# A change to a kernel

A Trainium2 kernel in raw Bass. Each change is traced through the code before it is run; then its result is given, and at the end why.

## The inputs

The reference program's inputs, by name, type and shape:

~~~text
x: float32 [4, 256, 128]
ctx_1024: float32 [4, 512, 128]
g_xattn: float32 [1]
g_ffn: float32 [1]
L0_xattn_Wq: float32 [1024, 128]
L0_xattn_bq: float32 [1024]
L0_xattn_Wk: float32 [1024, 128]
L0_xattn_bk: float32 [1024]
L0_xattn_Wv: float32 [1024, 128]
L0_xattn_bv: float32 [1024]
L0_xattn_Wo: float32 [128, 1024]
L0_xattn_bo: float32 [128]
L0_ffn_router_w: float32 [8, 128]
L0_ffn_w_gate: float32 [8, 128, 256]
L0_ffn_w_up: float32 [8, 128, 256]
L0_ffn_w_down: float32 [8, 256, 128]
L0_ffn_sw_gate: float32 [128, 256]
L0_ffn_sw_up: float32 [128, 256]
L0_ffn_sw_down: float32 [256, 128]
L0_ffn_gate_w: float32 [1, 128]
~~~

## The kernel

This version passes the check below. Parts that the changes do not touch are left out, as marked.

~~~python
from contextlib import ExitStack
import concourse.bass as bass
from concourse import mybir
P = 128
ALU = mybir.AluOpType
ACT = mybir.ActivationFunctionType
AX = mybir.AxisListType
F32 = mybir.dt.float32
F16 = mybir.dt.float16
BF16 = mybir.dt.bfloat16
ACT_SCALE = 4.0
W_SCALE = 16.0
PROJ_SCALE = ACT_SCALE * W_SCALE
ROW_SCALE = 2048.0
EPS = 1e-5
NEVER = 4.0
def flamingo_block(nc, xs, ctxT, small, wqkv, woT, bo, wffn, out):
    T, E = xs.shape
    HP = wqkv.shape[1]
    NB = 4
    L = T // NB
    S = ctxT.shape[1] // NB
    D = 64
    NT = T // P
    KT = S // P
    QT = L // P
    NE = wffn.shape[0]
    NR = NE - 1
    FT = 2
    UN = 2 * NB
    EXP_SCALE = 1.0 / (8.0 * PROJ_SCALE * PROJ_SCALE)
    HALF = T // 2
    assert E == P and L == 256 and S == 512 and T == 1024 and HP == 8 and NE == 9
    with ExitStack() as ctx:
        def sb(name, shape, dt):
            return ctx.enter_context(nc.sbuf_tensor(name, shape, dt))
        def sem(name):
            return ctx.enter_context(nc.semaphore(name))
        x_in = sb("x_in", [P, NT, P], F32)
# ... lines 40 to 48 left out
        wo = sb("wo", [P, HP, P], F32)
# ... lines 50 to 54 left out
        bias_v = cols[:, 2 + 2 * HP:2 + 3 * HP]
        router = cols[:, 2 + 3 * HP:2 + 3 * HP + NE]
        bias_pair = sb("bias_pair", [P, 2, 2], F32)
        bo_row = sb("bo_row", [1, P], F32)
        tanh_g = sb("tanh_g", [P, 2], F32)
        attn_gate = sb("attn_gate", [P, 1], F32)
        q_hi = sb("q_hi", [P, T], F16)
        q_lo = sb("q_lo", [P, T], F16)
        k_hi = sb("k_hi", [P, NB * S], F16)
        k_lo = sb("k_lo", [P, NB * S], F16)
        k_both = sb("k_both", [P, 2, 2, NB * S], F16)
        k_row = sb("k_row", [P, 2, 2, NB * S], F16)
        q_twice = sb("q_twice", [P, 2, 2, T], F16)
        q_row = sb("q_row", [P, 2, 2, T], F16)
        v_sb = sb("v_sb", [P, 2, NB * KT, P], F32)
# ... lines 70 to 75 left out
        ones = sb("ones", [P, P], F32)
# ... lines 77 to 94 left out
        bias_out = sb("bias_out", [P, P], F32)
# ... lines 96 to 110 left out
        bvw = v_sb[:, 1, 0:HP, :]
# ... lines 112 to 117 left out
        banks = [ctx.enter_context(nc.psum_tensor(f"bank{i}", [P, 512], F32)) for i in range(8)]
        near = [banks[0], banks[1]]
        score = [banks[2], banks[3]]
        outs = [banks[4], banks[5]]
        misc = [banks[6], banks[7]]
# ... lines 123 to 130 left out
        summed stored tanh_done gate_ready mid_start router_hi_done""".split()
        s = {n: sem(n) for n in names}
        block = ctx.enter_context(nc.Block())
        GROUP = {(1, 0): 0, (1, 1): 1, (2, 0): 2, (2, 1): 3, (3, 0): 4, (3, 1): 5, (4, 0): 6, (5, 0): 7,
                 (6, 0): 8, (7, 0): 9}
        FIRST_ORDER = (2, 0, 3, 4, 5, 1, 6, 7, 8, 9)
        def loop_pairs(eng, body):
            body(0, 0, True, False)
            with eng.Fori(0, (HP - 2) // 2) as i:
                body(2 * i + 1, 1, False, False)
                body(2 * i + 2, 0, False, False)
            body(HP - 1, 1, False, True)
        GU_BANKS = ((banks[2], banks[4]), (banks[3], banks[5]), (banks[0], banks[1]))
        GU_SLOT = ((0, 1, 2, 1), (0, 2, 1, 2))
        GU_BACK = (4, 3, 3, 2)
# ... lines 146 to 153 left out
        def _(sp):
            xv = xs.rearrange("(t p) e -> p t e", p=P)
            def load_x(h):
                sp.dma_start(x_in[:, 4 * h:4 * h + 4, :], xv[:, 4 * h:4 * h + 4, :]).then_inc(s[f"x{h}_loaded"], 16)
            def load_ctx(n):
                sp.dma_start(ctx32[:, n * S:(n + 1) * S], ctxT[:, n * S:(n + 1) * S]).then_inc(s[f"ctx{n}_loaded"], 16)
# ... lines 160 to 163 left out
            for n in range(1, NB):
                load_ctx(n)
            sp.dma_start(wo[:, :, :], woT.rearrange("(h p) e -> p h e", p=P)).then_inc(s["wo_loaded"], 16)
            sp.dma_start(bo_row[:, :], bo).then_inc(s["bo_loaded"], 16)
            sp.dma_start(w_qkv[:, 1:HP, :], wqkv[:, 1:HP, :]).then_inc(s["w_rest_loaded"], 16)
            for e in range(2):
                sp.dma_start(wf[:, e, :], wffn[e]).then_inc(s[f"wf{e}_loaded"], 16)
            sp.wait_ge(s["lo_done"], 2)
            for h in range(2):
                rows = slice(D * h, D * h + D)
                for half in (slice(0, D), slice(D, P)):
                    sp.dma_start(k_both[half, 0, h, 0:S], (k_hi if half.start == 0 else k_lo)[rows, 0:S]).then_inc(s[f"start_near{h}"], 16)
                    sp.dma_start(q_twice[half, 0, h, 0:HALF], q_hi[rows, 0:HALF]).then_inc(s[f"start_near{h}"], 16)
                sp.dma_start(k_row[0:D, 0, h, 0:S], k_hi[rows, 0:S]).then_inc(s[f"start_row{h}"], 16)
                sp.dma_start(q_row[0:D, 0, h, 0:HALF], q_lo[rows, 0:HALF]).then_inc(s[f"start_row{h}"], 16)
            sp.wait_ge(s["lo_done"], 5)
            for h in range(2):
                rows = slice(D * h, D * h + D)
                sp.dma_start(k_both[0:D, 0, h, S:], k_hi[rows, S:]).then_inc(s[f"k{h}_moved"], 16)
                sp.dma_start(k_both[D:P, 0, h, S:], k_lo[rows, S:]).then_inc(s[f"k{h}_moved"], 16)
                sp.dma_start(k_row[0:D, 0, h, S:], k_hi[rows, S:]).then_inc(s["row_moved"], 16)
            sp.wait_ge(s["lo_done"], 6)
            for h in range(2):
                rows = slice(D * h, D * h + D)
                sp.dma_start(q_twice[0:D, 0, h, HALF:], q_hi[rows, HALF:]).then_inc(s["q_moved"], 16)
                sp.dma_start(q_twice[D:P, 0, h, HALF:], q_hi[rows, HALF:]).then_inc(s["q_moved"], 16)
                sp.dma_start(q_row[0:D, 0, h, HALF:], q_lo[rows, HALF:]).then_inc(s["q_moved"], 16)
            def move(hp1, par1, first):
                sp.wait_ge(s["lo_done"], 6 * hp1 + 2)
                if not first:
                    sp.wait_ge(s["scores_done"], 16 * hp1 - 16)
                for h in range(2):
                    rows = slice(D * h, D * h + D)
                    sp.dma_start(q_twice[0:D, par1, h, :], q_hi[rows, :]).then_inc(s["q_moved"], 16)
                    sp.dma_start(q_twice[D:P, par1, h, :], q_hi[rows, :]).then_inc(s["q_moved"], 16)
                    sp.dma_start(q_row[0:D, par1, h, :], q_lo[rows, :]).then_inc(s["q_moved"], 16)
# ... lines 200 to 211 left out
            def load_expert(e, par):
                sp.wait_ge(s["wf_done"], 2 * e - 2)
                sp.dma_start(wf[:, par:par + 1, :], wffn[bass.ds(e, 1)].rearrange("e p f -> p e f")).then_inc(s[f"wf{par}_loaded"], 16)
# ... lines 215 to 224 left out
        def _(pool):
            pool.memset(ident[:, :], 0.0).then_inc(s["pool_step"], 1)
            pool.memset(neg_ident[:, :], 0.0).then_inc(s["pool_step"], 1)
            pool.wait_ge(s["pool_step"], 2)
            pool.affine_select(out=ident[:, :], in_=ident[:, :], compare_op=ALU.not_equal, fill=1.0, base=0,
                               pattern=[[-1, P]], channel_multiplier=1).then_inc(s["consts"], 1)
            pool.affine_select(out=neg_ident[:, :], in_=neg_ident[:, :], compare_op=ALU.not_equal,
                               fill=-1.0 / ROW_SCALE, base=0, pattern=[[-1, P]], channel_multiplier=1).then_inc(s["consts"], 1)
            pool.memset(max_cols[:, :, :, :], 0.0).then_inc(s["consts"], 1)
            pool.memset(ones16[:, :], 1.0)
            pool.memset(ones[:, :], 1.0).then_inc(s["consts"], 1)
            for par in range(2):
                pool.wait_ge(s["consts"], 4 + 2 * par)
                pool.memset(q_row[D:P, par, :, :].bitcast(F32), 0.0).then_inc(s["consts"], 1)
                pool.wait_ge(s["consts"], 5 + 2 * par)
                pool.memset(k_row[D:P, par, :, :].bitcast(F32), 0.0).then_inc(s["pool_step"], 1)
                pool.wait_ge(s["pool_step"], 3 + par)
                pool.memset(k_row[D:D + 1, par, :, :], ROW_SCALE).then_inc(s["consts"], 1)
            pool.wait_ge(s["consts"], 8)
            for e in range(NR):
                last = pool.memset(order_e[:, e:e + 1], float(NR - e))
            last.then_inc(s["consts"], 1)
            def low_sums(m, n):
                pool.wait_ge(s["sum_hi_done"], m + 1)
                slots = slice(n % 2 * 2, n % 2 * 2 + 2)
                pool.tensor_tensor(sum_lo[:, slots, :], prob_sum[:, slots, :], sum_hi[:, slots, :],
                                  ALU.subtract).then_inc(s["sum_lo_done"], 1)
            def low_o(m, hp, n):
                pool.wait_ge(s["oT_hi_done"], m + 1)
                pool.tensor_tensor(oT_lo[:, bass.ds(hp, 1), n * L:(n + 1) * L], o_norm[:, n % 2:n % 2 + 1, :],
                                   oT_hi[:, bass.ds(hp, 1), n * L:(n + 1) * L], ALU.subtract).then_inc(s["oT_done"], 1)
            def body(hp, par, first, last):
                for u in range(UN):
                    U, n, slot = hp * UN + u, u // 2, (u // 2) % 2 * 2 + u % 2
                    if u % 2 == 1 and (not first or n >= 1):
                        low_sums(4 * hp + n - 1, (n - 1) % 2)
                    if not first or u >= 1:
                        pool.wait_ge(s["sums_done"], U)
                    pool.wait_ge(s["probs_done"], 2 * U + 2)
                    pool.tensor_tensor(part_sum[:, :], probs[:, slot, 0:2 * L], probs[:, slot, 2 * L:4 * L],
                                       ALU.add).then_inc(s["sums_half"], 1)
                    pool.wait_ge(s["sums_half"], U + 1)
                    if u % 2 == 0 and (not first or n >= 2):
                        pool.wait_ge(s["sum_lo_done"], 4 * hp + n - 1)
                    pool.tensor_tensor(prob_sum[:, slot, :], part_sum[:, 0:L], part_sum[:, L:2 * L],
                                       ALU.add).then_inc(s["sums_done"], 1)
                    if u % 2 == 1:
                        if n >= 2:
                            low_o(4 * hp + n - 2, hp, n - 2)
                        elif not first:
                            low_o(4 * hp + n - 2, hp - 1, n + 2)
# ... lines 276 to 286 left out
        def _(act):
# ... lines 288 to 291 left out
            def split_w(hp, par):
                act.activation(w_hi[:, par:par + 1, :], w_qkv[:, bass.ds(hp, 1), :], ACT.Copy,
                               scale=W_SCALE).then_inc(s["w_hi_done"], 1)
            def rstd_guess(half, at):
                act.wait_ge(s["stats_done"], at + 1)
                act.activation(ln_var[:, 4 * half:4 * half + 4], mean_var[:, 4 * half:4 * half + 4, 1], ACT.Ln,
                               bias=eps_col[:, 0:1]).then_inc(s["ln_half"], 1)
                act.wait_ge(s["ln_half"], at + 1)
                act.activation(rstd0[:, 4 * half:4 * half + 4], ln_var[:, 4 * half:4 * half + 4], ACT.Exp,
                               scale=-0.5).then_inc(s["var_ready"], 1)
            def high_x(half, at):
                act.wait_ge(s["transposed"], at + 1)
                act.activation(xT_hi[:, half * HALF:(half + 1) * HALF], (outs if at < 2 else misc)[half][:, :],
                               ACT.Copy).then_inc(s["xT_hi_done"], 1)
            def high_ctx(n):
                act.wait_ge(s[f"ctx{n}_loaded"], 16)
                act.activation(ctx_hi[:, n * S:(n + 1) * S], ctx32[:, n * S:(n + 1) * S], ACT.Copy,
                               scale=ACT_SCALE).then_inc(s["ctx_hi_done"], 1)
            def evacuate(hp1, par1, j, g, first):
                act.wait_ge(s["projected"], 10 * hp1 + j + 1)
                if j == 0:
                    act.wait_ge(s["bias_done"], hp1 + 1)
                if g < 2:
                    if g == 0 and not first:
                        act.wait_ge(s["q_moved"], 96 * hp1)
                    act.activation(q_hi[:, g * 512:(g + 1) * 512], misc[j % 2][:, :], ACT.Identity,
                                   bias=bias_pair[:, par1, 0:1]).then_inc(s["hi_done"], 1)
                elif g < 6:
                    if g == 2 and not first:
                        act.wait_ge(s["k0_moved"], 32 * hp1)
                        act.wait_ge(s["k1_moved"], 32 * hp1)
                        act.wait_ge(s["row_moved"], 32 * hp1)
                    act.activation(k_hi[:, (g - 2) * 512:(g - 1) * 512], misc[j % 2][:, :], ACT.Identity,
                                   bias=bias_pair[:, par1, 1:2]).then_inc(s["hi_done"], 1)
                else:
                    act.activation(v_sb[:, par1, (g - 6) * KT:(g - 5) * KT, :], misc[j % 2][:, :].rearrange("p (a b) -> p a b", a=KT),
                                   ACT.Copy).then_inc(s["v_done"], 1)
            def place_shift(U, u, par, qt):
                act.wait_ge(s["shift_made"], 2 * U + qt + 1)
                at = u // 2 * L + qt * P
                act.activation(q_row[D:D + 1, par, u % 2, at:at + P], near[qt][D:D + 1, 0:P],
                               ACT.Copy).then_inc(s["shift_done"], 1)
            def reciprocal_guess(m, n, first=False):
                if not first:
                    act.wait_ge(s["psum_read"], m)
                act.wait_ge(s["pv_done"], m + 1)
                act.activation(ln_den[:, :], outs[n % 2][:, L:2 * L], ACT.Ln).then_inc(s["ln_done"], 1)
                act.wait_ge(s["ln_done"], m + 1)
                act.activation(rec_den[:, :], ln_den[:, :], ACT.Exp, scale=-1.0).then_inc(s["rec_done"], 1)
            def high_o(m, hp, n):
                act.wait_ge(s["div_done"], m + 1)
                act.activation(oT_hi[:, bass.ds(hp, 1), n * L:(n + 1) * L], o_norm[:, n % 2:n % 2 + 1, :],
                               ACT.Copy).then_inc(s["oT_hi_done"], 1)
            act.wait_ge(s["w_first_loaded"], 16)
            split_w(0, 0)
            rstd_guess(0, 0)
            high_ctx(0)
            rstd_guess(1, 1)
            evacuate(0, 0, 0, 2, True)
            high_x(0, 0)
            high_ctx(1)
            evacuate(0, 0, 1, 0, True)
            high_ctx(2)
            high_ctx(3)
            high_x(1, 1)
            for j in range(2, 9):
                evacuate(0, 0, j, FIRST_ORDER[j], True)
            act.wait_ge(s["consts"], 5)
            place_shift(0, 0, 0, 0)
            place_shift(0, 0, 0, 1)
            evacuate(0, 0, 9, 9, True)
            def split_gate_up(e, par):
                act.wait_ge(s[f"wf{par}_loaded"], 8 * (e - par) + 16)
                act.activation(wf_hi[:, par, 0:512], wf[:, par, 0:512], ACT.Copy, scale=W_SCALE).then_inc(s["wf_hi_done"], 1)
            def split_down(par):
                act.activation(wf_hi[:, par, 512:768], wf[:, par, 512:768], ACT.Copy, scale=W_SCALE).then_inc(s["wf_hi_done"], 1)
            def high_sums(m, n):
                act.wait_ge(s["sums_done"], 2 * m + 2)
                slots = slice(n % 2 * 2, n % 2 * 2 + 2)
                act.activation(sum_hi[:, slots, :], prob_sum[:, slots, :], ACT.Copy).then_inc(s["sum_hi_done"], 1)
            def body(hp, par, first, last):
                for u in range(UN):
                    U, n, h = hp * UN + u, u // 2, u % 2
                    slot = n % 2 * 2 + h
                    if u == UN - 1 and first:
                        act.wait_ge(s["consts"], 7)
                    if u == 0 and not last:
                        if first:
                            act.wait_ge(s["w_rest_loaded"], 16)
                        split_w(hp + 1, 1 - par)
                    if first and u == 2:
                        act.wait_ge(s["wo_loaded"], 16)
                        act.activation(wo_hi[:, :, :], wo[:, :, :], ACT.Copy, scale=W_SCALE).then_inc(s["wo_hi_done"], 1)
                        act.activation(router_hi[:, :], router, ACT.Copy, scale=W_SCALE).then_inc(s["router_hi_done"], 1)
                    if last and u == 2:
                        act.wait_ge(s["k0_moved"], 32 * HP)
                        act.wait_ge(s["k1_moved"], 32 * HP)
                        act.wait_ge(s["row_moved"], 32 * HP)
                        for e in range(2):
                            split_gate_up(e, e)
                            split_down(e)
                    for half in range(2):
                        if u < UN - 1:
                            place_shift(U + 1, u + 1, par, half)
                        elif not last:
                            place_shift(U + 1, 0, 1 - par, half)
                        act.wait_ge(s["scores_done"], 2 * U + half + 1)
                        if half == 0 and (not first or n >= 2):
                            act.wait_ge(s["values_done"], 4 * hp + n - 1)
                        act.activation(probs[:, slot, half * 512:(half + 1) * 512], score[half][:, :], ACT.Exp,
                                       scale=EXP_SCALE).then_inc(s["probs_done"], 1)
                        if not last and (u, half) in GROUP:
                            evacuate(hp + 1, 1 - par, GROUP[u, half], GROUP[u, half], False)
                        if (h, half) == (1, 0) and (not first or n >= 1):
                            high_sums(4 * hp + n - 1, (n - 1) % 2)
                        if not first or n >= 2:
                            if (h, half) == (0, 1):
                                reciprocal_guess(4 * hp + n - 2, n % 2, first and n == 2)
                        if (h, half) == (0, 0):
                            if n >= 3:
                                high_o(4 * hp + n - 3, hp, n - 3)
                            elif not first:
                                high_o(4 * hp + n - 3, hp - 1, n + 1)
# ... lines 415 to 429 left out
            def expert(e, par, first, last):
                for c in range(4):
                    C = 4 * e + c
# ... lines 433 to 458 left out
        def _(dve):
            dve.memset(eps_col[:, :], EPS)
            def layer_stats(src, tiles, at):
                for t in tiles:
                    dve.bn_stats(stats[:, t, :], src[:, t, :]).then_inc(s["stats_half"], 1)
                for j, t in enumerate(tiles):
                    dve.wait_ge(s["stats_half"], at + j + 1)
                    last = dve.bn_aggr(mean_var[:, t, :], stats[:, t, :])
                return last
            def layer_norm(src, half, at):
                hs = slice(4 * half, 4 * half + 4)
                step = 3 * at
                dve.wait_ge(s["var_ready"], at + 1)
                dve.wait_ge(s["stats_done"], at + 1)
                dve.scalar_tensor_tensor(newton[:, hs], mean_var[:, hs, 1], EPS, rstd0[:, hs], ALU.add,
                                         ALU.mult).then_inc(s["rstd_done"], 1)
                dve.wait_ge(s["rstd_done"], step + 1)
                dve.scalar_tensor_tensor(newton2[:, hs], newton[:, hs], -0.5 * ACT_SCALE, rstd0[:, hs], ALU.mult,
                                         ALU.mult).then_inc(s["rstd_done"], 1)
                dve.wait_ge(s["rstd_done"], step + 2)
                dve.scalar_tensor_tensor(rstd[:, hs], newton2[:, hs], 1.5 * ACT_SCALE, rstd0[:, hs], ALU.add,
                                         ALU.mult).then_inc(s["rstd_done"], 1)
                dve.wait_ge(s["rstd_done"], step + 3)
                for t in range(4 * half, 4 * half + 4):
                    dve.tensor_scalar(x_norm[:, t, :], src[:, t, :], mean_var[:, t, 0:1], rstd[:, t:t + 1],
                                      ALU.subtract, ALU.mult).then_inc(s["normed"], 1)
            def low_x(half, at):
                dve.wait_ge(s["xT_hi_done"], at + 1)
                dve.tensor_tensor(xT_lo[:, half * HALF:(half + 1) * HALF], (outs if at < 2 else misc)[half][:, :],
                                  xT_hi[:, half * HALF:(half + 1) * HALF], ALU.subtract).then_inc(s["xT_done"], 1)
            def low_w(hp, par):
                dve.tensor_scalar(bias_pair[:, par:par + 1, :], bias_qk[:, bass.ds(hp, 1), :], PROJ_SCALE, None,
                                  ALU.mult).then_inc(s["bias_done"], 1)
                dve.wait_ge(s["w_hi_done"], hp + 1)
                dve.scalar_tensor_tensor(w_lo[:, par:par + 1, :], w_qkv[:, bass.ds(hp, 1), :], W_SCALE,
                                         w_hi[:, par:par + 1, :], ALU.mult, ALU.subtract).then_inc(s["w_done"], 1)
            def low_ctx(n):
                dve.wait_ge(s["ctx_hi_done"], n + 1)
                dve.scalar_tensor_tensor(ctx_lo[:, n * S:(n + 1) * S], ctx32[:, n * S:(n + 1) * S], ACT_SCALE,
                                         ctx_hi[:, n * S:(n + 1) * S], ALU.mult, ALU.subtract).then_inc(s["ctx_done"], 1)
            def low_part(hp1, par1, j, g):
                dve.wait_ge(s["hi_done"], 6 * hp1 + j + 1)
                if j == 0:
                    dve.wait_ge(s["bias_done"], hp1 + 1)
                if g < 2:
                    lo, hi, b, at = q_lo, q_hi, bias_pair[:, par1, 0:1], g * 512
                else:
                    lo, hi, b, at = k_lo, k_hi, bias_pair[:, par1, 1:2], (g - 2) * 512
                dve.scalar_tensor_tensor(lo[:, at:at + 512], misc[j % 2][:, :], b, hi[:, at:at + 512],
                                         ALU.add, ALU.subtract).then_inc(s["lo_done"], 1)
            def take_max(U, u, qt, first):
                dve.wait_ge(s["near_done"], 2 * U + qt + 1)
                if not first:
                    dve.wait_ge(s["shift_made"], 2 * U + qt - 3)
                dve.tensor_reduce(max_cols[:, u % 2, qt, D:D + 1], near[qt][:, :], AX.X, ALU.max).then_inc(s["max_done"], 1)
            def divide(m, n, first=False):
                if not first:
                    dve.wait_ge(s["div_done"], m)
                dve.wait_ge(s["rec_done"], m + 1)
                dve.tensor_tensor(den_rec[:, :], outs[n % 2][:, L:2 * L], rec_den[:, :], ALU.mult).then_inc(s["div_half"], 1)
                dve.tensor_tensor(o_rec[:, :], outs[n % 2][:, 0:L], rec_den[:, :], ALU.mult).then_inc(s["psum_read"], 1)
                dve.wait_ge(s["div_half"], m + 1)
                dve.wait_ge(s["psum_read"], m + 1)
                dve.scalar_tensor_tensor(o_norm[:, n % 2, :], den_rec[:, :], -2.0, o_rec[:, :], ALU.add,
                                         ALU.mult).then_inc(s["div_done"], 1)
            def low_gate_up(e, par):
                dve.wait_ge(s["wf_hi_done"], 2 * e + 1)
                dve.scalar_tensor_tensor(wf_lo[:, par, 0:512], wf[:, par, 0:512], W_SCALE, wf_hi[:, par, 0:512],
                                         ALU.mult, ALU.subtract).then_inc(s["wf_done"], 1)
            def low_down(e, par):
                dve.wait_ge(s["wf_hi_done"], 2 * e + 2)
                dve.scalar_tensor_tensor(wf_lo[:, par, 512:768], wf[:, par, 512:768], W_SCALE, wf_hi[:, par, 512:768],
                                         ALU.mult, ALU.subtract).then_inc(s["wf_done"], 1)
            dve.wait_ge(s["x0_loaded"], 16)
            layer_stats(x_in, range(0, 4), 0).then_inc(s["stats_done"], 1)
            dve.wait_ge(s["cols_loaded"], 16)
            low_w(0, 0)
            low_ctx(0)
            layer_norm(x_in, 0, 0)
            dve.wait_ge(s["x1_loaded"], 16)
            layer_stats(x_in, range(4, 8), 4).then_inc(s["stats_done"], 1)
            low_part(0, 0, 0, FIRST_ORDER[0])
            low_x(0, 0)
            low_ctx(1)
            layer_norm(x_in, 1, 1)
            low_part(0, 0, 1, FIRST_ORDER[1])
            low_ctx(2)
            low_ctx(3)
            low_x(1, 1)
            for j in range(2, 6):
                low_part(0, 0, j, FIRST_ORDER[j])
            dve.wait_ge(s["wo_loaded"], 16)
            dve.wait_ge(s["bo_loaded"], 16)
            dve.scalar_tensor_tensor(bvw, wo[:, :, :], W_SCALE, bias_v.unsqueeze(2).broadcast_to([P, HP, P]),
                                     ALU.mult, ALU.mult).then_inc(s["bias_prod"], 1)
            dve.tensor_scalar(bo_row[:, :], bo_row[:, :], W_SCALE, None, ALU.mult).then_inc(s["bias_prod"], 1)
            dve.wait_ge(s["consts"], 4)
            for i in range(4):
                take_max(i // 2, i // 2, i % 2, True)
            dve.wait_ge(s["bias_sum"], 1)
            dve.tensor_scalar(bias_out[:, :], outs[0][:, 0:P], 1.0 / W_SCALE, None, ALU.mult).then_inc(s["bias_out_done"], 1)
            def body(hp, par, first, last):
                for u in range(UN):
                    U, n, h = hp * UN + u, u // 2, u % 2
                    if u == 0 and not last:
                        low_w(hp + 1, 1 - par)
                    if first and u == 1:
                        dve.wait_ge(s["tanh_done"], 1)
                        dve.wait_ge(s["bias_out_done"], 1)
                        dve.tensor_scalar(attn_gate[:, :], tanh_g[:, 0:1], -1.0 / (PROJ_SCALE * W_SCALE), None,
                                          ALU.mult).then_inc(s["gate_ready"], 1)
                        dve.scalar_tensor_tensor(x_mid[:, :, :], bias_out[:, :].unsqueeze(1).broadcast_to([P, NT, P]),
                                                 tanh_g[:, 0:1], x_in[:, :, :], ALU.mult, ALU.add).then_inc(s["mid_start"], 1)
                    if first and u == 4:
                        dve.wait_ge(s["wo_hi_done"], 1)
                        dve.scalar_tensor_tensor(wo_lo[:, :, :], wo[:, :, :], W_SCALE, wo_hi[:, :, :], ALU.mult,
                                                 ALU.subtract).then_inc(s["wo_done"], 1)
                        dve.wait_ge(s["router_hi_done"], 1)
                        dve.scalar_tensor_tensor(router_lo[:, :], router, W_SCALE, router_hi[:, :], ALU.mult,
                                                 ALU.subtract).then_inc(s["router_done"], 1)
                    if last and u == 4:
                        for e in range(2):
                            low_gate_up(e, e)
                            low_down(e, e)
                    for half in range(2):
                        if not (last and u >= UN - 2):
                            take_max(U + 2, u, half, False)
                        if not last and GROUP.get((u, half), 9) < 6:
                            low_part(hp + 1, 1 - par, GROUP[u, half], GROUP[u, half])
                        if (h, half) == (1, 0) and (not first or n >= 2):
                            if not first:
                                dve.wait_ge(s["oT_done"], 4 * hp + n - 3)
                            divide(4 * hp + n - 2, n % 2, first and n == 2)
# ... lines 592 to 616 left out
            def link(ins):
                count[0] += 1
                ins.then_inc(s["route"], 1)
                dve.wait_ge(s["route"], count[0])
            def over_experts(col):
                return col[:, :].unsqueeze(2).broadcast_to([P, NT, NR])
# ... lines 623 to 634 left out
            def pick(dst, src):
                link(dve.tensor_reduce(r_m[:, :], src[:, :, :], AX.X, ALU.max))
                link(dve.tensor_tensor(r_a[:, :, :], src[:, :, :], over_experts(r_m), ALU.is_ge))
                link(dve.tensor_tensor(r_b[:, :, :], r_a[:, :, :], order, ALU.mult))
                link(dve.tensor_reduce(r_s[:, :], r_b[:, :, :], AX.X, ALU.max))
                link(dve.tensor_tensor(dst[:, :, :], r_b[:, :, :], over_experts(r_s), ALU.is_equal))
            def route_first():
                dve.wait_ge(s["consts"], 9)
                pick(first_e, prob_e)
                link(dve.scalar_tensor_tensor(r_c[:, :, :], first_e[:, :, :], -NEVER, prob_e[:, :, :], ALU.mult, ALU.add))
            def route_second():
                pick(r_a, r_c)
                link(dve.tensor_tensor(r_b[:, :, :], r_a[:, :, :], first_e[:, :, :], ALU.add))
                link(dve.tensor_tensor(mix[:, :, 0:NR], r_b[:, :, :], prob_e[:, :, :], ALU.mult))
            def route_gate():
                link(dve.tensor_scalar(r_s[:, :], gate_e[:, :], 1.0, None, ALU.add))
                link(dve.reciprocal(mix[:, :, NR], r_s[:, :]))
                dve.tensor_scalar(mix[:, :, :], mix[:, :, :], tanh_g[:, 1:2], 1.0 / (PROJ_SCALE * W_SCALE), ALU.mult,
                                  ALU.mult).then_inc(s["mix_done"], 1)
            def combine(at, e, yb):
                dve.wait_ge(s["down_done"], at + 1)
                for t in range(4):
                    last = dve.scalar_tensor_tensor(x_mid[:, 4 * yb + t, :], misc[yb][:, t * P:(t + 1) * P],
# ... lines 658 to 660 left out
            def expert(e, par, first, last):
                second = isinstance(e, int) and e == 1
                for c in range(4):
                    C = 4 * e + c
# ... lines 665 to 695 left out
        def _(pe):
            def three(out_ap, lhs_hi, lhs_lo, rhs_hi, rhs_lo, start=True, stop=True):
                pe.matmul(out_ap, lhs_hi, rhs_hi, start=start, stop=False)
                pe.matmul(out_ap, lhs_hi, rhs_lo, start=False, stop=False)
                return pe.matmul(out_ap, lhs_lo, rhs_hi, start=False, stop=stop)
            def turn_x(half, at):
                for j in range(4):
                    pe.wait_ge(s["normed"], 4 * at + j + 1)
                    last = pe.transpose((outs if at < 2 else misc)[half][:, j * P:(j + 1) * P], x_norm[:, 4 * half + j, :], ident[:, :])
                last.then_inc(s["transposed"], 1)
            def project(hp1, par1, j, g, first):
                if j == 0:
                    pe.wait_ge(s["w_done"], hp1 + 1)
                if j >= 8:
                    pe.wait_ge(s["v_done"], 4 * hp1 + j - 7)
                elif j >= 2:
                    pe.wait_ge(s["lo_done"], 6 * hp1 + j - 1)
                elif not first:
                    pe.wait_ge(s["v_done"], 4 * hp1 + j - 1)
                out_ap = misc[j % 2]
                if g < 2:
                    cols = slice(g * 512, (g + 1) * 512)
                    last = three(out_ap[:, :], w_hi[:, par1, 0:P], w_lo[:, par1, 0:P], xT_hi[:, cols], xT_lo[:, cols])
                elif g < 6:
                    if first:
                        pe.wait_ge(s["ctx_done"], g - 1)
                    cols = slice((g - 2) * 512, (g - 1) * 512)
                    last = three(out_ap[:, :], w_hi[:, par1, P:2 * P], w_lo[:, par1, P:2 * P], ctx_hi[:, cols], ctx_lo[:, cols])
                else:
                    for kt in range(KT):
                        cols = slice(((g - 6) * KT + kt) * P, ((g - 6) * KT + kt + 1) * P)
                        last = three(out_ap[:, kt * P:(kt + 1) * P], ctx_hi[:, cols], ctx_lo[:, cols],
                                     w_hi[:, par1, 2 * P:3 * P], w_lo[:, par1, 2 * P:3 * P])
                last.then_inc(s["projected"], 1)
            def near_scores(u, par, qt):
                n, h = u // 2, u % 2
                cols = slice(n * L + qt * P, n * L + (qt + 1) * P)
                pe.matmul(near[qt][:, :], q_twice[:, par, h, cols], k_both[:, par, h, n * S:(n + 1) * S],
                          start=True, stop=True).then_inc(s["near_done"], 1)
            def turn_max(U, u, qt):
                pe.wait_ge(s["max_done"], 2 * U + qt + 1)
                pe.matmul(near[qt][:, 0:P], max_cols[:, u % 2, qt, :], neg_ident[:, :], start=True,
                          stop=True).then_inc(s["shift_made"], 1)
            def scores(U, u, par, half):
                n, h = u // 2, u % 2
                qs = slice(n * L, (n + 1) * L)
                for j in range(2):
                    kt = 2 * half + j
                    ks = slice(n * S + kt * P, n * S + (kt + 1) * P)
                    pe.matmul(score[half][:, j * L:(j + 1) * L], k_both[:, par, h, ks], q_twice[:, par, h, qs],
                              start=True, stop=False)
                    last = pe.matmul(score[half][:, j * L:(j + 1) * L], k_row[:, par, h, ks], q_row[:, par, h, qs],
                                     start=False, stop=True)
                last.then_inc(s["scores_done"], 1)
            def weigh_values(m, n, vpar, kt, guard):
                bank = outs[n % 2]
                if kt == 0:
                    pe.wait_ge(s["probs_done"], 4 * m + 4)
                    pe.wait_ge(s["v_done"], m + 1)
                    if guard:
                        pe.wait_ge(s["psum_read"], m - 1)
                for h in range(2):
                    last = pe.matmul(bank[D * h:D * h + D, 0:L], v_sb[:, vpar, n * KT + kt, D * h:D * h + D],
                                     probs[:, n % 2 * 2 + h, kt * L:(kt + 1) * L], start=(kt == 0), stop=(kt == 3))
                if kt == 3:
                    last.then_inc(s["values_done"], 1)
            def sum_probs(m, n):
# ... lines 763 to 767 left out
                pe.wait_ge(s["sum_lo_done"], m + 1)
                for h in range(2):
                    last = pe.matmul(bank[D * h:D * h + D, L:2 * L], ones16[:, :], sum_lo[:, n % 2 * 2 + h, :],
                                     start=False, stop=True)
                last.then_inc(s["pv_done"], 1)
            pe.wait_ge(s["consts"], 1)
            project(0, 0, 0, FIRST_ORDER[0], True)
            turn_x(0, 0)
            pe.wait_ge(s["xT_done"], 1)
            project(0, 0, 1, FIRST_ORDER[1], True)
            turn_x(1, 1)
            for j in range(2, 8):
                if FIRST_ORDER[j] == 1:
                    pe.wait_ge(s["xT_done"], 2)
                project(0, 0, j, FIRST_ORDER[j], True)
            pe.wait_ge(s["consts"], 6)
            pe.wait_ge(s["bias_prod"], 2)
            for hp in range(HP):
                pe.matmul(outs[0][:, 0:P], ones[:, :], bvw[:, hp, :], start=(hp == 0), stop=False)
            pe.matmul(outs[0][:, 0:P], ones[0:1, :], bo_row[:, :], start=False, stop=True).then_inc(s["bias_sum"], 1)
            project(0, 0, 8, FIRST_ORDER[8], True)
            pe.wait_ge(s["start_near0"], 64)
            for qt in range(QT):
                near_scores(0, 0, qt)
            project(0, 0, 9, FIRST_ORDER[9], True)
            pe.wait_ge(s["start_near1"], 64)
            for qt in range(QT):
                turn_max(0, 0, qt)
                pe.wait_ge(s["shift_done"], qt + 1)
                near_scores(1, 0, qt)
            turn_max(1, 1, 0)
            def body(hp, par, first, last):
                for u in range(UN):
                    U, n, h = hp * UN + u, u // 2, u % 2
                    for half in range(2):
                        if half == 0:
                            pe.wait_ge(s["shift_done"], 2 * U + 2)
                        if not first or u >= 1:
                            pe.wait_ge(s["probs_done"], 2 * U + half - 1)
                        if half == 0 and (u == 0 and not first or first and u == 2):
                            pe.wait_ge(s["row_moved"], 32 * hp + 32)
                        if first and u < 2 and half == 0:
                            pe.wait_ge(s[f"start_row{u}"], 32)
                        scores(U, u, par, half)
                        if not last and (u, half) in GROUP:
                            project(hp + 1, 1 - par, GROUP[u, half], GROUP[u, half], False)
                        if n >= 1:
                            if first and n == 1 and (h, half) == (0, 0):
                                pe.wait_ge(s["bias_out_done"], 1)
                            weigh_values(4 * hp + n - 1, n - 1, par, 2 * h + half, not first or n >= 3)
                        elif not first:
                            weigh_values(4 * hp + n - 1, NB - 1, 1 - par, 2 * h + half, True)
                        if (h, half) == (0, 1) and (not first or n >= 2):
                            sum_probs(4 * hp + n - 2, n % 2)
                        if not (last and u >= UN - 2):
                            pe.wait_ge(s["shift_done"], 2 * U + half + 3)
                            if u == UN - 2 and half == 0:
                                if first:
                                    pe.wait_ge(s["consts"], 8)
                                pe.wait_ge(s["q_moved"], 96 * hp + 192)
                                pe.wait_ge(s["k0_moved"], 32 * hp + 64)
                            if u == UN - 1 and half == 0:
                                pe.wait_ge(s["k1_moved"], 32 * hp + 64)
                            if first and half == 0:
                                if u < 2:
                                    pe.wait_ge(s[f"k{u}_moved"], 32)
                                if u == 2:
                                    pe.wait_ge(s["q_moved"], 96)
                            near_scores((u + 2) % UN, par if u < UN - 2 else 1 - par, half)
                        if half == 0:
                            if not (last and u == UN - 1):
                                turn_max(U + 1, (u + 1) % UN, 1)
                        elif not (last and u >= UN - 2):
                            turn_max(U + 2, (u + 2) % UN, 0)
# ... lines 842 to 919 left out
def kernel(x, ctx_1024, g_xattn, g_ffn, L0_xattn_Wq, L0_xattn_bq, L0_xattn_Wk, L0_xattn_bk, L0_xattn_Wv,
# ... lines 921 to 936 left out
    data = {
        "xs": x.reshape(B * Lq, Em),
        "ctxT": c.reshape(-1, Em).T,
        "small": np.concatenate([
            np.broadcast_to(a(g_xattn).reshape(1, 1), (128, 1)), np.broadcast_to(a(g_ffn).reshape(1, 1), (128, 1)),
            np.stack([a(L0_xattn_bq).reshape(pairs, 128).T, a(L0_xattn_bk).reshape(pairs, 128).T], axis=2).reshape(128, -1),
# ... lines 943 to 950 left out
    for name, value in data.items():
        value = np.ascontiguousarray(value)
        arrays[name] = value
        args[name] = nc.dram_tensor(name, value.shape, mb.dt.from_np(value.dtype), kind="ExternalInput").ap()
    y = nc.dram_tensor("y", (B * Lq, Em), mb.dt.float32, kind="ExternalOutput").ap()
# ... lines 956 to 959 left out
~~~

## The check

Each version is built for the chip and then run in the instruction-level simulator with its race detector on. The run must end, and the outputs must be finite and agree with the reference within bounds. A version can fail by a data race, a semaphore race, a deadlock, NaN or inf, wrong values, a read of memory that it has not written, or a refusal by the build. The simulator fills memory that was never written with NaN and refuses most reads of bytes that still belong to an earlier tile.

## Change 1, to the kernel above

~~~diff
--- before.py
+++ after.py
@@ -134,6 +134,8 @@
         GROUP = {(1, 0): 0, (1, 1): 1, (2, 0): 2, (2, 1): 3, (3, 0): 4, (3, 1): 5, (4, 0): 6, (5, 0): 7,
                  (6, 0): 8, (7, 0): 9}
         FIRST_ORDER = (2, 0, 3, 4, 5, 1, 6, 7, 8, 9)
+        def group_bank(j, first):
+            return (misc + score)[j % 4] if first else misc[j % 2]
         def loop_pairs(eng, body):
             body(0, 0, True, False)
             with eng.Fori(0, (HP - 2) // 2) as i:
@@ -168,11 +170,14 @@
             sp.dma_start(w_qkv[:, 1:HP, :], wqkv[:, 1:HP, :]).then_inc(s["w_rest_loaded"], 16)
             for e in range(2):
                 sp.dma_start(wf[:, e, :], wffn[e]).then_inc(s[f"wf{e}_loaded"], 16)
-            sp.wait_ge(s["lo_done"], 2)
+            sp.wait_ge(s["lo_done"], 1)
             for h in range(2):
                 rows = slice(D * h, D * h + D)
+                sp.dma_start(k_both[0:D, 0, h, 0:S], k_hi[rows, 0:S]).then_inc(s[f"start_near{h}"], 16)
+                sp.dma_start(k_both[D:P, 0, h, 0:S], k_lo[rows, 0:S]).then_inc(s[f"start_near{h}"], 16)
+                if h == 0:
+                    sp.wait_ge(s["lo_done"], 2)
                 for half in (slice(0, D), slice(D, P)):
-                    sp.dma_start(k_both[half, 0, h, 0:S], (k_hi if half.start == 0 else k_lo)[rows, 0:S]).then_inc(s[f"start_near{h}"], 16)
                     sp.dma_start(q_twice[half, 0, h, 0:HALF], q_hi[rows, 0:HALF]).then_inc(s[f"start_near{h}"], 16)
                 sp.dma_start(k_row[0:D, 0, h, 0:S], k_hi[rows, 0:S]).then_inc(s[f"start_row{h}"], 16)
                 sp.dma_start(q_row[0:D, 0, h, 0:HALF], q_lo[rows, 0:HALF]).then_inc(s[f"start_row{h}"], 16)
@@ -233,17 +238,19 @@
             pool.memset(max_cols[:, :, :, :], 0.0).then_inc(s["consts"], 1)
             pool.memset(ones16[:, :], 1.0)
             pool.memset(ones[:, :], 1.0).then_inc(s["consts"], 1)
+            pool.wait_ge(s["consts"], 4)
             for par in range(2):
-                pool.wait_ge(s["consts"], 4 + 2 * par)
-                pool.memset(q_row[D:P, par, :, :].bitcast(F32), 0.0).then_inc(s["consts"], 1)
-                pool.wait_ge(s["consts"], 5 + 2 * par)
-                pool.memset(k_row[D:P, par, :, :].bitcast(F32), 0.0).then_inc(s["pool_step"], 1)
-                pool.wait_ge(s["pool_step"], 3 + par)
                 pool.memset(k_row[D:D + 1, par, :, :], ROW_SCALE).then_inc(s["consts"], 1)
-            pool.wait_ge(s["consts"], 8)
+            pool.wait_ge(s["consts"], 6)
             for e in range(NR):
                 last = pool.memset(order_e[:, e:e + 1], float(NR - e))
             last.then_inc(s["consts"], 1)
+            pool.wait_ge(s["wo_loaded"], 16)
+            pool.wait_ge(s["cols_loaded"], 16)
+            pool.tensor_tensor(bvw, wo[:, :, :], bias_v.unsqueeze(2).broadcast_to([P, HP, P]), ALU.mult).then_inc(s["bias_prod"], 1)
+            for step, m in enumerate((HP // 2, HP // 4, HP // 8)):
+                pool.wait_ge(s["bias_prod"], step + 1)
+                pool.tensor_tensor(bvw[:, 0:m, :], bvw[:, 0:m, :], bvw[:, m:2 * m, :], ALU.add).then_inc(s["bias_prod"], 1)
             def low_sums(m, n):
                 pool.wait_ge(s["sum_hi_done"], m + 1)
                 slots = slice(n % 2 * 2, n % 2 * 2 + 2)
@@ -314,17 +321,17 @@
                 if g < 2:
                     if g == 0 and not first:
                         act.wait_ge(s["q_moved"], 96 * hp1)
-                    act.activation(q_hi[:, g * 512:(g + 1) * 512], misc[j % 2][:, :], ACT.Identity,
+                    act.activation(q_hi[:, g * 512:(g + 1) * 512], group_bank(j, first)[:, :], ACT.Identity,
                                    bias=bias_pair[:, par1, 0:1]).then_inc(s["hi_done"], 1)
                 elif g < 6:
                     if g == 2 and not first:
                         act.wait_ge(s["k0_moved"], 32 * hp1)
                         act.wait_ge(s["k1_moved"], 32 * hp1)
                         act.wait_ge(s["row_moved"], 32 * hp1)
-                    act.activation(k_hi[:, (g - 2) * 512:(g - 1) * 512], misc[j % 2][:, :], ACT.Identity,
+                    act.activation(k_hi[:, (g - 2) * 512:(g - 1) * 512], group_bank(j, first)[:, :], ACT.Identity,
                                    bias=bias_pair[:, par1, 1:2]).then_inc(s["hi_done"], 1)
                 else:
-                    act.activation(v_sb[:, par1, (g - 6) * KT:(g - 5) * KT, :], misc[j % 2][:, :].rearrange("p (a b) -> p a b", a=KT),
+                    act.activation(v_sb[:, par1, (g - 6) * KT:(g - 5) * KT, :], group_bank(j, first)[:, :].rearrange("p (a b) -> p a b", a=KT),
                                    ACT.Copy).then_inc(s["v_done"], 1)
             def place_shift(U, u, par, qt):
                 act.wait_ge(s["shift_made"], 2 * U + qt + 1)
@@ -342,21 +349,22 @@
                 act.wait_ge(s["div_done"], m + 1)
                 act.activation(oT_hi[:, bass.ds(hp, 1), n * L:(n + 1) * L], o_norm[:, n % 2:n % 2 + 1, :],
                                ACT.Copy).then_inc(s["oT_hi_done"], 1)
+            rstd_guess(0, 0)
             act.wait_ge(s["w_first_loaded"], 16)
             split_w(0, 0)
-            rstd_guess(0, 0)
             high_ctx(0)
+            high_x(0, 0)
+            evacuate(0, 0, 0, FIRST_ORDER[0], True)
+            evacuate(0, 0, 1, FIRST_ORDER[1], True)
+            high_ctx(1)
             rstd_guess(1, 1)
-            evacuate(0, 0, 0, 2, True)
-            high_x(0, 0)
-            high_ctx(1)
-            evacuate(0, 0, 1, 0, True)
             high_ctx(2)
+            evacuate(0, 0, 2, FIRST_ORDER[2], True)
             high_ctx(3)
+            evacuate(0, 0, 3, FIRST_ORDER[3], True)
             high_x(1, 1)
-            for j in range(2, 9):
+            for j in range(4, 9):
                 evacuate(0, 0, j, FIRST_ORDER[j], True)
-            act.wait_ge(s["consts"], 5)
             place_shift(0, 0, 0, 0)
             place_shift(0, 0, 0, 1)
             evacuate(0, 0, 9, 9, True)
@@ -373,8 +381,6 @@
                 for u in range(UN):
                     U, n, h = hp * UN + u, u // 2, u % 2
                     slot = n % 2 * 2 + h
-                    if u == UN - 1 and first:
-                        act.wait_ge(s["consts"], 7)
                     if u == 0 and not last:
                         if first:
                             act.wait_ge(s["w_rest_loaded"], 16)
@@ -496,7 +502,7 @@
                 dve.wait_ge(s["ctx_hi_done"], n + 1)
                 dve.scalar_tensor_tensor(ctx_lo[:, n * S:(n + 1) * S], ctx32[:, n * S:(n + 1) * S], ACT_SCALE,
                                          ctx_hi[:, n * S:(n + 1) * S], ALU.mult, ALU.subtract).then_inc(s["ctx_done"], 1)
-            def low_part(hp1, par1, j, g):
+            def low_part(hp1, par1, j, g, first=False):
                 dve.wait_ge(s["hi_done"], 6 * hp1 + j + 1)
                 if j == 0:
                     dve.wait_ge(s["bias_done"], hp1 + 1)
@@ -504,7 +510,7 @@
                     lo, hi, b, at = q_lo, q_hi, bias_pair[:, par1, 0:1], g * 512
                 else:
                     lo, hi, b, at = k_lo, k_hi, bias_pair[:, par1, 1:2], (g - 2) * 512
-                dve.scalar_tensor_tensor(lo[:, at:at + 512], misc[j % 2][:, :], b, hi[:, at:at + 512],
+                dve.scalar_tensor_tensor(lo[:, at:at + 512], group_bank(j, first)[:, :], b, hi[:, at:at + 512],
                                          ALU.add, ALU.subtract).then_inc(s["lo_done"], 1)
             def take_max(U, u, qt, first):
                 dve.wait_ge(s["near_done"], 2 * U + qt + 1)
@@ -531,32 +537,29 @@
                                          ALU.mult, ALU.subtract).then_inc(s["wf_done"], 1)
             dve.wait_ge(s["x0_loaded"], 16)
             layer_stats(x_in, range(0, 4), 0).then_inc(s["stats_done"], 1)
+            layer_norm(x_in, 0, 0)
             dve.wait_ge(s["cols_loaded"], 16)
             low_w(0, 0)
             low_ctx(0)
-            layer_norm(x_in, 0, 0)
+            low_x(0, 0)
             dve.wait_ge(s["x1_loaded"], 16)
             layer_stats(x_in, range(4, 8), 4).then_inc(s["stats_done"], 1)
-            low_part(0, 0, 0, FIRST_ORDER[0])
-            low_x(0, 0)
+            low_part(0, 0, 0, FIRST_ORDER[0], True)
+            low_part(0, 0, 1, FIRST_ORDER[1], True)
             low_ctx(1)
             layer_norm(x_in, 1, 1)
-            low_part(0, 0, 1, FIRST_ORDER[1])
             low_ctx(2)
+            low_part(0, 0, 2, FIRST_ORDER[2], True)
             low_ctx(3)
+            low_part(0, 0, 3, FIRST_ORDER[3], True)
             low_x(1, 1)
-            for j in range(2, 6):
-                low_part(0, 0, j, FIRST_ORDER[j])
-            dve.wait_ge(s["wo_loaded"], 16)
-            dve.wait_ge(s["bo_loaded"], 16)
-            dve.scalar_tensor_tensor(bvw, wo[:, :, :], W_SCALE, bias_v.unsqueeze(2).broadcast_to([P, HP, P]),
-                                     ALU.mult, ALU.mult).then_inc(s["bias_prod"], 1)
-            dve.tensor_scalar(bo_row[:, :], bo_row[:, :], W_SCALE, None, ALU.mult).then_inc(s["bias_prod"], 1)
+            for j in range(4, 6):
+                low_part(0, 0, j, FIRST_ORDER[j], True)
             dve.wait_ge(s["consts"], 4)
             for i in range(4):
                 take_max(i // 2, i // 2, i % 2, True)
             dve.wait_ge(s["bias_sum"], 1)
-            dve.tensor_scalar(bias_out[:, :], outs[0][:, 0:P], 1.0 / W_SCALE, None, ALU.mult).then_inc(s["bias_out_done"], 1)
+            dve.tensor_copy(bias_out[:, :], outs[0][:, 0:P]).then_inc(s["bias_out_done"], 1)
             def body(hp, par, first, last):
                 for u in range(UN):
                     U, n, h = hp * UN + u, u // 2, u % 2
@@ -639,7 +642,7 @@
                 link(dve.tensor_reduce(r_s[:, :], r_b[:, :, :], AX.X, ALU.max))
                 link(dve.tensor_tensor(dst[:, :, :], r_b[:, :, :], over_experts(r_s), ALU.is_equal))
             def route_first():
-                dve.wait_ge(s["consts"], 9)
+                dve.wait_ge(s["consts"], 7)
                 pick(first_e, prob_e)
                 link(dve.scalar_tensor_tensor(r_c[:, :, :], first_e[:, :, :], -NEVER, prob_e[:, :, :], ALU.mult, ALU.add))
             def route_second():
@@ -706,13 +709,16 @@
             def project(hp1, par1, j, g, first):
                 if j == 0:
                     pe.wait_ge(s["w_done"], hp1 + 1)
-                if j >= 8:
+                if first:
+                    if j >= 4:
+                        pe.wait_ge(s["lo_done"], j - 3)
+                elif j >= 8:
                     pe.wait_ge(s["v_done"], 4 * hp1 + j - 7)
                 elif j >= 2:
                     pe.wait_ge(s["lo_done"], 6 * hp1 + j - 1)
-                elif not first:
+                else:
                     pe.wait_ge(s["v_done"], 4 * hp1 + j - 1)
-                out_ap = misc[j % 2]
+                out_ap = group_bank(j, first)
                 if g < 2:
                     cols = slice(g * 512, (g + 1) * 512)
                     last = three(out_ap[:, :], w_hi[:, par1, 0:P], w_lo[:, par1, 0:P], xT_hi[:, cols], xT_lo[:, cols])
@@ -744,7 +750,8 @@
                     ks = slice(n * S + kt * P, n * S + (kt + 1) * P)
                     pe.matmul(score[half][:, j * L:(j + 1) * L], k_both[:, par, h, ks], q_twice[:, par, h, qs],
                               start=True, stop=False)
-                    last = pe.matmul(score[half][:, j * L:(j + 1) * L], k_row[:, par, h, ks], q_row[:, par, h, qs],
+                    last = pe.matmul(score[half][:, j * L:(j + 1) * L], k_row[0:D + 1, par, h, ks],
+                                     q_row[0:D + 1, par, h, qs],
                                      start=False, stop=True)
                 last.then_inc(s["scores_done"], 1)
             def weigh_values(m, n, vpar, kt, guard):
@@ -771,31 +778,34 @@
                                      start=False, stop=True)
                 last.then_inc(s["pv_done"], 1)
             pe.wait_ge(s["consts"], 1)
+            turn_x(0, 0)
+            pe.wait_ge(s["ctx_done"], 1)
             project(0, 0, 0, FIRST_ORDER[0], True)
-            turn_x(0, 0)
             pe.wait_ge(s["xT_done"], 1)
-            project(0, 0, 1, FIRST_ORDER[1], True)
+            for j in range(1, 4):
+                project(0, 0, j, FIRST_ORDER[j], True)
             turn_x(1, 1)
-            for j in range(2, 8):
+            for j in range(4, 8):
                 if FIRST_ORDER[j] == 1:
                     pe.wait_ge(s["xT_done"], 2)
                 project(0, 0, j, FIRST_ORDER[j], True)
-            pe.wait_ge(s["consts"], 6)
-            pe.wait_ge(s["bias_prod"], 2)
-            for hp in range(HP):
-                pe.matmul(outs[0][:, 0:P], ones[:, :], bvw[:, hp, :], start=(hp == 0), stop=False)
-            pe.matmul(outs[0][:, 0:P], ones[0:1, :], bo_row[:, :], start=False, stop=True).then_inc(s["bias_sum"], 1)
-            project(0, 0, 8, FIRST_ORDER[8], True)
             pe.wait_ge(s["start_near0"], 64)
             for qt in range(QT):
                 near_scores(0, 0, qt)
-            project(0, 0, 9, FIRST_ORDER[9], True)
+            project(0, 0, 8, FIRST_ORDER[8], True)
+            pe.wait_ge(s["consts"], 6)
             pe.wait_ge(s["start_near1"], 64)
             for qt in range(QT):
                 turn_max(0, 0, qt)
                 pe.wait_ge(s["shift_done"], qt + 1)
                 near_scores(1, 0, qt)
+            project(0, 0, 9, FIRST_ORDER[9], True)
+            pe.wait_ge(s["bias_prod"], 4)
+            pe.wait_ge(s["bo_loaded"], 16)
+            pe.matmul(outs[0][:, 0:P], ones[:, :], bvw[:, 0, :], start=True, stop=False)
+            pe.matmul(outs[0][:, 0:P], ones[0:1, :], bo_row[:, :], start=False, stop=True).then_inc(s["bias_sum"], 1)
             turn_max(1, 1, 0)
+            pe.wait_ge(s["v_done"], 2)
             def body(hp, par, first, last):
                 for u in range(UN):
                     U, n, h = hp * UN + u, u // 2, u % 2
@@ -822,8 +832,6 @@
                         if not (last and u >= UN - 2):
                             pe.wait_ge(s["shift_done"], 2 * U + half + 3)
                             if u == UN - 2 and half == 0:
-                                if first:
-                                    pe.wait_ge(s["consts"], 8)
                                 pe.wait_ge(s["q_moved"], 96 * hp + 192)
                                 pe.wait_ge(s["k0_moved"], 32 * hp + 64)
                             if u == UN - 1 and half == 0:
~~~

### Trace

Step 1. The diff in order.
- New `group_bank(j, first)`: banks misc0, misc1, score0, score1 in turn for the first pair, misc alone otherwise.
- SP: k_both start copies issue at `lo_done` 1, the rest at 2; `start_near{h}` keeps its copies.
- Pool: zero memsets of q_row and k_row rows D:P dropped; `consts` renumbered; bias product and a tree sum on bvw now run here on `bias_prod`.
- ACT: evacuate uses `group_bank`; prologue reordered; two `consts` waits dropped.
- DVE: low_part gets `first`; prologue reordered; bias product and bo_row scaling dropped; bias_out becomes a copy; route_first waits 7.
- PE: new project waits; second score matmul narrowed to 0:D+1; prologue reordered; bias sum becomes two matmuls; `v_done` 2 wait added; a `consts` 8 wait dropped.

Step 2. Banks of the first pair. Groups j=0..9 sit in misc0, misc1, score0, score1, misc0, misc1, score0, score1, misc0, misc1. Does a reuse overtake a reader? `pe.wait_ge(s["lo_done"], j - 3)` gives j=4 a wait of 1, j=5 of 2, j=6 of 3, j=7 of 4, j=8 of 5, j=9 of 6. Group j-4 is in every case one of the six q/k groups, and low_part increments `lo_done` in the same order. low_part itself waits `hi_done`, so ACT has read the bank too. Closed for j=4..9.

Step 3. Groups j=6 and 7 are value groups left in score0 and score1, with no `lo_done`. The next writer is scores(0,...) in body. Who holds it back? `pe.wait_ge(s["v_done"], 2)` stands just before body, and the first two `v_done` increments are evacuations of j=6 and 7 on ACT. Group 8 in misc0: project(1,1,0) waits `v_done` 4+0-1=3. Group 9 in misc1: j=1 waits 4. For j=2 in the second pair the wait is `lo_done` 7. A middle trip such as hp1=3 keeps the old formulas, 11 and 12 for j=0,1. The banks hold.

Step 4. Does the new prologue deadlock? DVE computes stats for half 0; ACT rstd_guess(0,0) needs `stats_done` 1 and gives `var_ready` 1; layer_norm gives `normed` 4. PE turn_x(0,0) gives `transposed` 1. ACT has by then done split_w and high_ctx(0), neither needing PE, and high_x follows. DVE low_w needs `w_hi_done` 1, low_ctx(0) needs `ctx_hi_done` 1, low_x needs `xT_hi_done` 1: all available. PE then has `ctx_done` 1 and projects group 0; `xT_done` 1 lets group 1 go.

Step 5. Continuing. DVE produces `stats_done` 2 before low_part, so ACT rstd_guess(1,1) is not blocked after evacuating 0 and 1 and high_ctx(1). DVE low_part 0, 1 need `hi_done` 2; low_ctx(1) needs `ctx_hi_done` 2; layer_norm(1,1) needs `var_ready` 2. PE project 2 is g=3, wait `ctx_done` 2. ACT high_ctx(2) precedes evacuate 2, so DVE low_ctx(2) gives `ctx_done` 3 and PE project 3 (g=4) proceeds. high_ctx(3) precedes evacuate 3. turn_x(1,1) has `normed` 8; high_x(1,1) and low_x(1,1) follow. project 4 (g=5) needs `ctx_done` 4 and project 5 (g=1) needs `xT_done` 2. Both come. No cycle so far.

Step 6. The tail. PE waits `start_near0` 64: two k copies and two q copies at 16 each, needing only `lo_done` 2. Project 8 needs `lo_done` 5, supplied without later PE work. ACT evacuates 6, 7, 8, then place_shift waits `shift_made` 1 and 2, produced by turn_max(0,0,qt) after project 8. PE's `shift_done` waits of 1 and 2 are met before ACT reaches evacuate 9. Project 9 follows. DVE has taken maxima 0..3 and waits `bias_sum`; PE supplies that after `bias_prod` 4, from Pool, which waits only loads. Then turn_max(1,1,0) needs `max_done` 3. It ends.

Step 7. SP copies at `lo_done` 1. FIRST_ORDER[0]=2 means columns 0:512 of k_hi and k_lo, which is S=512 exactly; the k copies read nothing else. q copies read columns 0:512 of q_hi, group j=1, after `lo_done` 2; q_row reads q_lo after 2 as well, and h=1 comes later in SP order. Closed.

Step 8. Dropped zeros. Does anything still read q_row or k_row above row D? The printed scores reads `k_row[0:D + 1, ...]` and `q_row[0:D + 1, ...]`, 65 partitions from 0. Rows 0:D come by DMA, row D of k_row from Pool memset for both parities, row D of q_row from place_shift. `consts` counts: two affine_selects 2, max_cols 3, ones 4, k_row 5 and 6, order_e 7. PE waits 6 before turn_max, ahead of every scores, covering neg_ident, ones16 (earlier on Pool, and each core works in order) and ones. The dropped ACT waits guarded only the vanished q_row memset against place_shift. route_first's 7 is the total.

Step 9. Pool bias. bvw is v_sb parity 1, slots 0:8. The product raises `bias_prod` to 1; steps wait 1, 2, 3 with m=4, 2, 1, ending at 4. Input and output overlap only element for element, and the other operand 4:8, 2:4, 1:2 is disjoint. The Trainium skill warns that successive Pool instructions are no barrier between cores; here waits exist and partitions stay put. All operands are SBUF, legal for GpSimd. bias_v comes from cols, covered by `cols_loaded`. Could ACT overwrite bvw early? evacuate(1,1,6,6) waits `projected` 17, issued by PE after the bias matmuls, and PE matmuls complete in order.

Step 10. Bias values. Previously product and bo_row carried W_SCALE, divided out by DVE; now none of the three does. ones times bvw[:,0,:] sums partitions; bo_row is added with `bo_loaded` waited on PE. Output goes to outs[0], whose high_x and low_x reads ended at `xT_done` 1. `bias_out_done` still guards weigh_values into outs[0] at u=2; outs[1] was read by `xT_done` 2.

Step 11. Removed DVE waits on `wo_loaded` and `bo_loaded`: wo_lo later waits `wo_hi_done`, and ACT waited the load first. bo_row has no visible other DVE reader. near banks: near_scores(1,0,qt) follows `shift_done`, turn_max follows `max_done`. eps_col is written by DVE ahead of the instructions leading to `stats_done` 1, so ACT's earlier rstd_guess still follows it.

Step 12. sum_probs, move and the late phases are partly left out; ACT's opening lines and any unseen wait on `consts` above 7 cannot be checked.

Step 13. No fault found. The riskiest access is scores writing score0 and score1 after value groups 6 and 7 used them; `pe.wait_ge(s["v_done"], 2)` closes it. The next is the removed zero fill, closed by the 0:D+1 slices. The forecast is that the version passes.

Verdict before the run: it passes the check (chance of passing: 88 in 100).

### Result

The version passed the check.

## Why change 1 passed

A near version failed with a data race:

~~~text
RaceCondition: Serialization hazard (Pool instruction with Q7 core 4 writing SBUF partitions 64-79 then Pool instruction with Q7 core 0 writing SBUF partitions 64-79): the earlier instruction is Pool instruction #12 and engine Pool is only synchronized with Pool instructions through #6 when the current instruction issues; two Q7 cores both reading, or both writing, the same 16 SBUF partitions at the same time can corrupt data and hang the Pool engine (seen on trn2 hardware). Make the Pool engine wait for the earlier instruction's completion before it issues the current one.
Earlier instruction:
[cut]
~~~

From that version to this one:

~~~diff
--- before.py
+++ after.py
@@ -239,6 +239,8 @@
             pool.memset(ones16[:, :], 1.0)
             pool.memset(ones[:, :], 1.0).then_inc(s["consts"], 1)
+            pool.wait_ge(s["consts"], 4)
             for par in range(2):
                 pool.memset(k_row[D:D + 1, par, :, :], ROW_SCALE).then_inc(s["consts"], 1)
+            pool.wait_ge(s["consts"], 6)
             for e in range(NR):
                 last = pool.memset(order_e[:, e:e + 1], float(NR - e))
~~~

The easiest place to break is the Pool memset `pool.memset(k_row[D:D + 1, par, :, :], ROW_SCALE)`, whose operand starts at partition 64. A Pool instruction counts its Q7 cores from its operand's start, so core 0 serves 64-79 there. In the full-height memset of `ones` just before, core 4 serves 64-79. The rule comes from the message: two cores both writing the same 16 partitions need a completion wait between them. The GPSIMD page adds that consecutive Pool instructions are no barrier between cores.

`pool.wait_ge(s["consts"], 4)` supplies that wait: two affine_selects, `max_cols` and `ones` make 4. The near version lacks it. Its message, core 4 then core 0 writing 64-79, fits this pair; the earlier instruction is cut, so it is likely the `ones` memset.

The two `k_row` memsets both use core 0 and keep their order. `pool.wait_ge(s["consts"], 6)` guards the reverse case, core 0 before the `order_e` memsets, provided those span all partitions as `order_e[:, e:e + 1]` suggests; leaving out only this wait was not run. In the kernel before the change, the waits inside the `par` loop and the wait for 8 did this work. The later bias operands start at partition 0.

On a chip. No chip run of this version is shown, and a pass in the simulator leaves that open.

The trace in hindsight. The forecast was right, but the trace never tested the access that broke the near version. Step 8 counts `consts` correctly (2, 3, 4, then 5 and 6, then 7) but treats the `k_row` memsets only as a source of row D. Step 9 recalls the Pool warning and applies it only to the bias sum, where operands start at partition 0. Step 13 names `scores` after the value groups as the riskiest access and omits the start at partition 64.

Step 6 is false in "which waits only loads": Pool also waits `pool_step` 2, `consts` 4 and 6, and `bias_prod` 1, 2 and 3, all raised by Pool, so no cycle follows. Step 1 is false in part: only the `h` = 0 `k_both` start copies issue at `lo_done` 1, since those of `h` = 1 come after the wait for 2 in SP order; nothing is read too early. The pass settles the doubts of step 12 for the simulator only.

To carry over. When a change removes or regroups Pool memsets, compare the start partitions of neighbouring Pool instructions and check that a completion wait separates two in which different cores, counted from each start, write the same 16 partitions.
